# A change to a kernel

A Trainium2 kernel in Tile for eight cores. Each change is traced through the code before it is run; then its result is given, and at the end why.

## The inputs

From the reference program:

~~~python
kernel_name = 'mk_seq_postln_d1_jaxref_r4_920df3'
_drawn_inputs = setup_float32
def setup_float32(seed: int=0):
    np.random.seed(seed)
    _w = jnp.asarray
    def _L0_attn_setup():
        import jax, jax.numpy as jnp
        import numpy as np
        B, T, C, H = (2, 512, 256, 16)
        HS = C // H
        def _rope_cos_sin(t, hs):
            pos = jnp.arange(t, dtype=jnp.float32)[:, None]
            i = jnp.arange(1, hs // 2 + 1, dtype=jnp.float32)[None]
            theta = 1.0 / 10000.0 ** (2.0 * (i - 1.0) / hs)
            ang = pos * theta
            return (jnp.cos(ang), jnp.sin(ang))
        def _apply_rope(u, cos, sin):
            u2 = u.reshape(*u.shape[:-1], HS // 2, 2)
            x0, x1 = (u2[..., 0], u2[..., 1])
            c = cos[None, None]
            s = sin[None, None]
            r0 = x0 * c - x1 * s
            r1 = x0 * s + x1 * c
            return jnp.stack([r0, r1], axis=-1).reshape(u.shape)
        key = jax.random.key(0)
        ks = jax.random.split(key, 5)
        return {'x': jax.random.normal(ks[0], (B, T, C), dtype=jnp.float32), 'W_qkv': jax.random.normal(ks[1], (C, 3 * C), dtype=jnp.float32) * 0.02, 'b_qkv': jax.random.normal(ks[2], (3 * C,), dtype=jnp.float32) * 0.02, 'W_proj': jax.random.normal(ks[3], (C, C), dtype=jnp.float32) * 0.02, 'b_proj': jax.random.normal(ks[4], (C,), dtype=jnp.float32) * 0.02}
    _L0_attn_in = _L0_attn_setup()
    def _L0_ffn_setup():
        import jax, jax.numpy as jnp
        import numpy as np
        B, S, D = (4, 512, 256)
        E = 8
        DFF = 1024
        CAP_FACTOR = 1.25
        key = jax.random.key(0)
        ks = jax.random.split(key, 4)
        std_gate = float(np.sqrt(0.1 / D))
        inputs = jax.random.normal(ks[0], (B, S, D), dtype=jnp.float32)
        gate_w = jax.random.normal(ks[1], (E, D), dtype=jnp.float32) * std_gate
        w1 = jax.random.normal(ks[2], (E, D, DFF), dtype=jnp.float32) * (1.0 / np.sqrt(D))
        b1 = jnp.zeros((E, DFF), dtype=jnp.float32)
        w2 = jax.random.normal(ks[3], (E, DFF, D), dtype=jnp.float32) * (1.0 / np.sqrt(DFF))
        b2 = jnp.zeros((E, D), dtype=jnp.float32)
        return {'inputs': inputs, 'gate_w': gate_w, 'w1': w1, 'b1': b1, 'w2': w2, 'b2': b2}
    _L0_ffn_in = _L0_ffn_setup()
    _d = {'L0_attn_x': _L0_attn_in['x'], 'L0_attn_W_qkv': _L0_attn_in['W_qkv'], 'L0_attn_b_qkv': _L0_attn_in['b_qkv'], 'L0_attn_W_proj': _L0_attn_in['W_proj'], 'L0_attn_b_proj': _L0_attn_in['b_proj'], 'L0_ffn_gate_w': _L0_ffn_in['gate_w'], 'L0_ffn_w1': _L0_ffn_in['w1'], 'L0_ffn_b1': _L0_ffn_in['b1'], 'L0_ffn_w2': _L0_ffn_in['w2'], 'L0_ffn_b2': _L0_ffn_in['b2']}
    _x0 = _d['L0_attn_x']
    _d['L0_attn_x'] = jax.random.normal(jax.random.fold_in(jax.random.key(0), 1), (2, 2048, 256), dtype=_x0.dtype)
    del _x0
    return _d
def setup_float32(seed=0):
    import zlib
    import numpy as np
    out = dict(_drawn_inputs(seed))
    spreads = {'L0_ffn_b1': (0.0, 0.569), 'L0_ffn_b2': (0.0, 0.406)}
    factors = {'L0_attn_W_qkv': 6.14, 'L0_attn_b_qkv': 4.281, 'L0_attn_W_proj': 3.342}
    for name, (base, spread) in spreads.items():
        noise = np.random.default_rng([zlib.crc32(name.encode()), seed]).standard_normal(out[name].shape)
        drawn = base * np.exp(spread * noise) if base else spread * noise
        out[name] = jnp.asarray(drawn.astype(out[name].dtype))
    for name, factor in factors.items():
        out[name] = (out[name] * factor).astype(out[name].dtype)
    return out
def setup_inputs():
    return {k: jnp.asarray(v).astype(jnp.bfloat16) for k, v in setup_float32(0).items()}
~~~

## The kernel

This version passes the check below. Parts that the changes do not touch are left out, as marked.

~~~python
import contextlib
import numpy as np
import ml_dtypes
import concourse.bass as bass
import concourse.tile as tile
from concourse import mybir
from concourse.libnrt import PhysicalAddress, get_dma_mask_from_physical, logical_to_physical_core_id
F32 = mybir.dt.float32
BF = mybir.dt.bfloat16
H16 = mybir.dt.float16
U32 = mybir.dt.uint32
ALU = mybir.AluOpType
ACTF = mybir.ActivationFunctionType
AX = mybir.AxisListType
ALL = [list(range(8))]
T, C, NE, DFF, CAP = 2048, 256, 8, 1024, 640
# ... lines 17 to 24 left out
def _consts():
    p = np.arange(128)
    same = (p[:, None] // 32) == (p[None, :] // 32)
    fold = same & ((p[:, None] % 16) == (p[None, :] % 16))
    tri = p[None, :] >= p[:, None]
    strip = p[:, None] // 32 == np.arange(4)[None, :]
    bf = np.concatenate([np.eye(128), tri, np.ones((128, 128)), strip], 1).astype(ml_dtypes.bfloat16)
    iota = np.broadcast_to(np.arange(512)[None, :], (128, 512))
# ... lines 33 to 35 left out
    eoff = np.broadcast_to(SL * np.arange(8)[None, :] - 1, (128, 8))
    io8 = np.broadcast_to(np.arange(8)[None, :], (128, 8))
# ... lines 38 to 41 left out
    ang = t[None, :] * theta[:, None]
    cs = np.repeat(np.cos(ang), 2, axis=0)
    sn = np.repeat(np.sin(ang), 2, axis=0)
    tab = np.tile(np.concatenate([cs, sn], 0), (4, 1)).astype(np.float16)
    start = np.array([[128 * c, 1024 + 128 * c] for c in range(8)])
    lt = (start[None, None] < start.T[:, :, None, None].transpose(1, 0, 2, 3)).astype(np.float32).reshape(8, 32)
    tab32 = np.tile(np.concatenate([cs, sn], 0), (4, 1)).astype(np.float32)
    return bf, h16, f32, tab, lt, tab32
def kernel(tc, ins, outs):
    nc = tc.nc
    V, S, G, PE = nc.vector, nc.scalar, nc.gpsimd, nc.tensor
    x = ins["L0_attn_x"]
    out = outs[0]
    cb, ch, cf, ctab, clt, ctab32 = _consts()
    d_bf = nc.inline_tensor(cb, name="cst_bf")
    d_h = nc.inline_tensor(ch, name="cst_h")
    d_f = nc.inline_tensor(cf, name="cst_f")
    d_t = nc.inline_tensor(ctab, name="cst_t")
    d_t32 = nc.inline_tensor(ctab32, name="cst_t32")
    d_lt = nc.inline_tensor(clt, name="cst_lt")
    with contextlib.ExitStack() as st:
# ... lines 63 to 72 stand in the diff
            return p1.tile(shape, dt, name=name, tag="N")
        S.preload_act_table_set("natural_log_exp_and_others")
        kbf = cp.tile([128, 388], BF, name="kbf")
        kh = cp.tile([128, 384 + 512], H16, name="kh")
        kf = cp.tile([128, 128 + 4 + 4 + 8 + 8], F32, name="kf")
        tab = cp.tile([128, T], H16, name="tab")
        w = cp.tile([128, 2, 192], BF, name="w")
        wb = cp.tile([1, 192], BF, name="wb")
        xb = cp.tile([128, 16, 256], BF, name="xb", tag="A")
        def load_x(c):
            nc.sync.dma_start(out=xb[:, 4 * c:4 * c + 4, :],
                              in_=x[0, 512 * c:512 * c + 512, :].rearrange("(t p) d -> p t d", p=128))
        def load_tab(c):
            (nc.scalar if c == 0 else nc.sync).dma_start(out=tab[:, 512 * c:512 * c + 512], in_=d_t[:, 512 * c:512 * c + 512])
        nc.scalar.dma_start(out=kbf[:], in_=d_bf[:, :])
        load_x(0)
        nc.sync.dma_start(out=w[:], in_=ins["L0_attn_W_qkv"].rearrange("(k p) c -> p k c", p=128))
        nc.scalar.dma_start(out=wb[:], in_=ins["L0_attn_b_qkv"][:].unsqueeze(0))
        load_tab(0)
        nc.scalar.dma_start(out=kh[:], in_=d_h[:, :])
        wq = cp.tile([128, 2, 128], BF, name="wq")
        wk = cp.tile([128, 2, 128], BF, name="wk")
# ... lines 95 to 97 left out
        def strips(dst, src, o, copy, neg):
            sv = src.rearrange("p (m c) -> p m c", c=48)
            dv = dst.rearrange("p (m c) -> p m c", c=32)
            copy(out=dv[:, :, 0:16], in_=sv[:, :, o:o + 16])
# ... lines 102 to 104 left out
            copy(out=d2[:, :, :, 1], in_=s2[:, :, :, 0])
        def vneg(o_, i_):
            V.tensor_scalar(out=o_, in0=i_, scalar1=-1.0, scalar2=None, op0=ALU.mult)
        def sneg(o_, i_):
            S.activation(out=o_, in_=i_, func=ACTF.Copy, scale=-1.0)
        wf = w[:].rearrange("p k c -> p (k c)")
        strips(wk[:].rearrange("p k c -> p (k c)"), wf, 16, V.tensor_copy, vneg)
        strips(wq[:].rearrange("p k c -> p (k c)"), wf, 0, S.copy, sneg)
        S.copy(out=wvv[:].rearrange("p k (h c) -> p (k h) c", c=16), in_=wf.rearrange("p (m c) -> p m c", c=48)[:, :, 32:48])
# ... lines 114 to 117 left out
        identb, tri, onesb, strip = kbf[:, 0:128], kbf[:, 128:256], kbf[:, 256:384], kbf[:, 384:388]
# ... lines 119 to 126 left out
        nc.sync.dma_start(out=rows[:, 0:256], in_=ins["L0_attn_b_proj"][:].unsqueeze(0))
# ... lines 128 to 137 left out
        def load_expert(e, hold_back=False):
# ... lines 139 to 142 left out
        for e in range(3):
            load_expert(e)
        pid = nc.sync.partition_id()
        ltt = cp.tile([128, 32], F32, name="ltt")
        nc.sync.dma_start(out=ltt[:], in_=d_lt[bass.ds(pid, 1), :].broadcast_to([128, 32]))
# ... lines 148 to 150 left out
        tq = cp.tile([128, T], H16, name="tq")
        tk = cp.tile([128, T], H16, name="tk")
        kk = cp.tile([128, T], H16, name="kk")
        va = cp.tile([128, 16, 4, 32], H16, name="va")
        G.memset(va[:], 1.0)
        yn = cp.tile([128, T], H16, name="yn")
        def prep_x(c, tp=None):
            tp = pN([128, 2, 4, 128], BF, name="tp")[:] if tp is None else tp
            for k in range(2):
                for t in range(4):
                    PE.transpose(tp[:, k, t, :], xb[:, 4 * c + t, 128 * k:128 * k + 128], identb)
            if c == 0:
                V.tensor_copy(out=xT[:, 0, 0:512], in_=tp[:, 0].rearrange("p t q -> p (t q)"))
                S.copy(out=xT[:, 1, 0:512], in_=tp[:, 1].rearrange("p t q -> p (t q)"))
            else:
                V.tensor_copy(out=xT[:, :, 512 * c:512 * c + 512], in_=tp.rearrange("p k t q -> p k (t q)"))
        def prep_q(c, dst, ww, bi, q=None):
            cs, xs_ = slice(512 * c, 512 * c + 512), slice(512 * c, 512 * c + 512)
            q = pN([128, 512], name="q")[:] if q is None else q
            for k in range(2):
                PE.matmul(q, lhsT=ww[:, k, :], rhs=xT[:, k, xs_], start=k == 0, stop=k == 1)
            V.scalar_tensor_tensor(out=dst[:, cs], in0=q, scalar=bcol[:, bi:bi + 1], in1=tab[:, cs],
                                   op0=ALU.add, op1=ALU.mult)
        def prep_f(c, kf_=None, copy=V.tensor_copy):
            cs = slice(512 * c, 512 * c + 512)
            kf_ = pN([128, 512], name="kf_")[:] if kf_ is None else kf_
            PE.matmul(kf_, lhsT=fold, rhs=tk[:, cs], start=True, stop=True)
            copy(out=kk[:, cs], in_=kf_)
        def prep_v(c):
            vp = pN([128, 4, 64], name="vp")
            for t in range(4):
                ts = slice(512 * c + 128 * t, 512 * c + 128 * t + 128)
                for k in range(2):
                    PE.matmul(vp[:, t, :], lhsT=xT[:, k, ts], rhs=wvv[:, k, :], start=k == 0, stop=k == 1)
            V.tensor_tensor(out=va[:, 4 * c:4 * c + 4, :, 0:16],
                            in0=vp[:].rearrange("p t (h d) -> p t h d", d=16),
                            in1=bcol[:, 64:128].rearrange("p (h d) -> p h d", d=16).unsqueeze(1).broadcast_to([128, 4, 4, 16]),
                            op=ALU.add)
        bcol = cp.tile([128, 128], F32, name="bcol")
        def biases():
# ... lines 191 to 269 stand in the diff
            V.transpose(out=ot[:], in_=O[:])
            o3 = ot[:].rearrange("p (b r) -> p b r", r=32)
            rc = wp.tile([128, 16], F32, name="rc")
            V.reciprocal(out=rc[:], in_=o3[:, :, 16])
            yt = wp.tile([128, 512], H16, name="yt")
            V.tensor_tensor(out=yt[:].rearrange("p (b r) -> p b r", r=32), in0=o3,
                            in1=rc[:].unsqueeze(2).broadcast_to([128, 16, 32]), op=ALU.mult)
            V.transpose(out=yn[:, 512 * c:512 * c + 512], in_=yt[:])
        gT = cp.tile([128, 2, 8], BF, name="gT")
        ngs = cp.tile([128, 8], F32, name="ngs")
        xid = cp.tile([128, 2, 264], BF, name="xid")
        b1c = cp.tile([128, 8, 8], F32, name="b1c")
        G.memset(xid[:], 0.0)
        wT = wp.tile([128, 2, 4, 128], BF, name="wT")
        def setup_gate(i):
            if i == 0:
                tg = pN([128, 2, 8], BF, name="tg")
                for k in range(2):
                    PE.transpose(tg[:, k, :], gw[:, 128 * k:128 * k + 128], identb[0:8, 0:8])
                V.tensor_copy(out=gT[:], in_=tg[:])
# ... lines 290 to 292 left out
            if i == 1:
                tw = pN([128, 2, 4, 128], BF, name="tw")
# ... lines 295 to 298 left out
            if i == 2:
                gp = pN([128, 64], name="gp")
# ... lines 301 to 310 left out
                V.tensor_scalar(out=ngs[:], in0=gp[:, 32:40], scalar1=-1.0, scalar2=None, op0=ALU.mult)
                V.tensor_copy(out=rows[:, 256:264], in_=gp[0:1, 40:48])
                V.tensor_tensor(out=rows[:, 264:272], in0=gp[0:1, 40:48], in1=rows[:, 256:264], op=ALU.subtract)
        def setup_experts():
            tb = pN([128, 64], BF, name="tb")
# ... lines 316 to 319 left out
        def squares(c):
            cs = slice(512 * c, 512 * c + 512)
            for i, src in enumerate((tq, tk)):
                G.tensor_tensor(out=sq[:, i, cs], in0=src[:, cs], in1=src[:, cs], op=ALU.mult)
        def norms():
            np_ = pN([128, 2, 16, 4], name="np_")
# ... lines 326 to 330 left out
        def spread():
            mp_ = p1.tile([8, 2, 128], F32, name="mp_", tag="O")
            for i in range(2):
                PE.matmul(mp_[:, i, :], lhsT=m2[:, i:i + 1].broadcast_to([128, 8]), rhs=identf, start=True, stop=True)
            mps.append(mp_)
        def bound():
            m1 = wp.tile([8, 2], F32, name="m1")
            V.tensor_reduce(out=m1[:], in_=mps[0][:], axis=AX.X, op=ALU.max)
            V.tensor_tensor(out=cnt[:, 4:5], in0=m1[:, 0:1], in1=m1[:, 1:2], op=ALU.mult)
        xr = cp.tile([128, 8, 2, 2, 128], BF, name="xr")
        def send_x():
            with tc.collective(replica_groups=ALL, shared_outs=[xr[:]], sems=1) as cc:
                tot = 0
                xv = xT[:].rearrange("p k (h s f) -> p k h s f", h=2, s=8)
                for k in range(2):
                    for o in range(2):
                        tot += cc.remote_dma_broadcast_einops(xr[:, :, k, o, :], xv[:, k, o], remote_sem=cc.sems[0],
                                                              rearrange="R p S f -> S p R f")
                cc.wait_inc(cc.sems[0], tot, acquire=[xr[:]])
        recv = [cp.tile([128, 8, 128], H16, name=f"recv{o}") for o in range(2)]
        def send_y(o):
            with tc.collective(replica_groups=ALL, shared_outs=[recv[o][:]], sems=1) as cc:
                inc = cc.remote_dma_broadcast_einops(
                    recv[o][:], yn[:, 1024 * o:1024 * o + 1024].rearrange("p (s f) -> p s f", s=8),
                    remote_sem=cc.sems[0], rearrange="R p S f -> S p R f")
                cc.wait_inc(cc.sems[0], inc, acquire=[recv[o][:]])
        x1h = cp.tile([128, 2, 2, 256], H16, name="x1h")
# ... lines 358 to 364 left out
        def rstd_of(mv, n):
            r = small([128, n], F32, "rstd")
            S.activation(out=r[:], in_=mv[:, :, 1], func=ACTF.Ln, bias=eps[:])
            S.activation(out=r[:], in_=r[:], func=ACTF.Exp, scale=-0.5)
            return r
        x1s = cp.tile([128, 2, 2, 256], F32, name="x1s")
        def slow_attention():
# ... lines 372 to 380 left out
            V.tensor_tensor(out=negm, in0=tri, in1=identb, op=ALU.subtract)
            V.tensor_scalar(out=negm, in0=negm, scalar1=-1e30, scalar2=None, op0=ALU.mult)
            V.memset(yq, 0.0)
            for c in range(4):
                cs = slice(512 * c, 512 * c + 512)
# ... lines 386 to 388 left out
                for k in range(2):
                    tp = pN([128, 4, 128], BF, name="tps")
# ... lines 391 to 393 left out
                for dst, ww, bi in ((qs, wq, 0), (ks, wk, 1)):
                    pq_ = pN([128, 512], name="pq_")
                    for k in range(2):
                        PE.matmul(pq_[:], lhsT=ww[:, k, :], rhs=xs_[:, k, :], start=k == 0, stop=k == 1)
                    V.scalar_tensor_tensor(out=tt if bi else dst[:, cs], in0=pq_[:], scalar=bcol[:, bi:bi + 1], in1=t32,
                                           op0=ALU.add, op1=ALU.mult)
                pf = pN([128, 512], name="pf")
                PE.matmul(pf[:], lhsT=foldf, rhs=tt, start=True, stop=True)
                V.tensor_copy(out=ks[:, cs], in_=pf[:])
            for qt in range(16):
                nch, dcol = qt // 4 + 1, 128 * (qt % 4)
                for h in range(4):
                    hs = slice(32 * h, 32 * h + 32)
# ... lines 407 to 409 left out
                    for ch in range(nch):
                        wd = 512 if ch < nch - 1 else dcol + 128
                        sp = pt6.tile([128, 512], F32, name="sb")
                        sc.append((sp, wd))
                        PE.matmul(sp[:, 0:wd], lhsT=qs[hs, 128 * qt:128 * qt + 128], rhs=ks[hs, 512 * ch:512 * ch + wd],
                                  start=True, stop=True)
                        if ch == nch - 1:
                            V.tensor_tensor(out=sp[:, dcol:wd], in0=sp[:, dcol:wd], in1=negm, op=ALU.add)
                        V.tensor_reduce(out=m4[:, ch:ch + 1], in_=sp[:, 0:wd], axis=AX.X, op=ALU.max)
                    nm = wp.tile([128, 1], F32, name="nm")
                    V.tensor_reduce(out=nm[:], in_=m4[:, 0:nch], axis=AX.X, op=ALU.max)
                    V.tensor_scalar(out=nm[:], in0=nm[:], scalar1=-0.25, scalar2=None, op0=ALU.mult)
                    for ch, (sp, wd) in enumerate(sc):
                        S.activation(out=pb[:, 512 * ch:512 * ch + wd], in_=sp[:, 0:wd], func=ACTF.Exp, scale=0.25,
                                     bias=nm[:], accum_out=l4[:, ch:ch + 1])
# ... lines 425 to 427 left out
                    for j0 in range(0, qt + 1, 8):
                        n = min(8, qt + 1 - j0)
                        tp = pN([128, 8, 128], BF, name="tpp")
# ... lines 431 to 433 left out
                    yo = pN([128, 16], name="yo")
                    for j in range(qt + 1):
                        PE.matmul(yo[:], lhsT=pT[:, j, :], rhs=va[:, j, h, 0:16], start=j == 0, stop=j == qt)
                    V.tensor_scalar(out=yq[:, 32 * h:32 * h + 16], in0=yo[:], scalar1=ls[:], scalar2=None, op0=ALU.mult)
                yT = pN([128, 128], H16, name="yT")
# ... lines 439 to 441 left out
        def dense(m):
            o = m.o
            x1t = m.xs[:].rearrange("p k (b t) -> p k b t", b=4)
            tp = pN([128, 2, 2, 128], H16, name="tpd")
            for k in range(2):
                for b in range(2):
                    PE.transpose(tp[:, k, b, :], x1h[:, b, o, 128 * k:128 * k + 128], identh)
# ... lines 449 to 451 left out
            acc = [small([128, 264], F32, "z") for _ in range(2)]
            for b in range(2):
                pz = pN([128, 256], name="pz")
                PE.matmul(pz[:], lhsT=m.mT[:, b, :], rhs=b2r[:], start=True, stop=True)
                V.tensor_copy(out=acc[b][:, 0:256], in_=pz[:])
            for e in range(8):
                hts = []
                for i in range(4):
# ... lines 460 to 466 left out
                    V.tensor_tensor(out=hv, in0=hp[:].rearrange("p (j t) -> p j t", j=2),
                                    in1=b1c[:, e, 2 * i:2 * i + 2].unsqueeze(2).broadcast_to([128, 2, 256]), op=ALU.add)
                    V.tensor_scalar(out=hv, in0=hv, scalar1=0.0, scalar2=None, op0=ALU.max)
                    hts.append(hv)
                for b in range(2):
                    yp = pN([128, 256], name="ypd")
# ... lines 473 to 475 left out
                    V.scalar_tensor_tensor(out=acc[b][:, 0:256], in0=yp[:], scalar=mf[:, b, e:e + 1], in1=acc[b][:, 0:256],
                                           op0=ALU.mult, op1=ALU.add)
            return [acc[b][:, 0:256] for b in range(2)]
        class Moe:
            def __init__(self, o):
                self.o, self.tail = o, False
# ... lines 482 to 492 left out
            def proj_x(self, b, pj):
                self.pj[b] = pj
                PE.matmul(pj[:, 0:264], lhsT=onesb[0:1, :], rhs=rows[0:1, 0:264], start=True, stop=False)
                PE.matmul(pj[:, 256:264], lhsT=onesb[0:1, :], rhs=rows[0:1, 264:272], start=False, stop=False)
                for k in range(2):
                    PE.matmul(pj[:, 0:264], lhsT=xr[:, 4 * b, k, self.o, :], rhs=xid[:, k, :], start=False, stop=False)
            def proj_y(self, b):
                o, pj, mv = self.o, self.pj[b], self.mv
                for g in range(4):
                    PE.matmul(pj[:, 0:264], lhsT=recv[o][:, 4 * b + g, :], rhs=wpj[:, g, 0:264], start=False, stop=False)
                    PE.matmul(pj[:, 256:264], lhsT=recv[o][:, 4 * b + g, :], rhs=wpj[:, g, 264:272], start=False, stop=g == 3)
                if self.tail:
                    z = pj
                else:
                    z = small([128, 264], F32, "z")
                    V.tensor_copy(out=z[:], in_=pj[:, 0:264])
                    z = z[:]
                self.z[b] = z
                s6 = small([128, 6], F32, "s6")
                V.bn_stats(out=s6[:], in_=z[:, 0:256])
                V.bn_aggr(out=mv[:, b, :], in_=s6[:])
                V.scalar_tensor_tensor(out=self.lg[:, b, :], in0=ngs[:], scalar=mv[:, b, 0:1], in1=z[:, 256:264],
                                       op0=ALU.mult, op1=ALU.add)
                V.max_with_indices(out_max=self.mx[:, b, :], out_indices=self.ix[:, b, :], in_=self.lg[:, b, :])
            def normal(self, dst):
                for b in range(2):
                    if self.tail:
                        S.activation(out=dst[:, b, self.o, :], in_=self.z[b][:, 0:256], func=ACTF.Identity,
                                     scale=self.rstd[:, b:b + 1], bias=self.nmr[:, b:b + 1])
                    else:
                        V.tensor_scalar(out=dst[:, b, self.o, :], in0=self.z[b][:, 0:256], scalar1=self.mv[:, b, 0:1],
                                        scalar2=self.rstd[:, b:b + 1], op0=ALU.subtract, op1=ALU.mult)
            def gate1(self):
                o = self.o
                V.tensor_tensor(out=mask[:, :, o, :], in0=io8.unsqueeze(1).broadcast_to([128, 2, 8]),
                                in1=self.ix[:, :, 0:1].broadcast_to([128, 2, 8]), op=ALU.is_equal)
                self.rstd = rstd_of(self.mv, 2)
                if self.tail:
                    V.scalar_tensor_tensor(out=self.nmr[:], in0=self.mv[:, :, 0], scalar=-1.0, in1=self.rstd[:],
                                           op0=ALU.mult, op1=ALU.mult)
                self.soff = small([128, 2], F32, "soff")
                V.tensor_scalar(out=self.soff[:], in0=self.ix[:, :, 0], scalar1=float(SL), scalar2=-1.0, op0=ALU.mult, op1=ALU.add)
            def gate2(self):
                o = self.o
                ip = pN([128, 3, 2, 8], name="ip")
                mk = mask[:, :, o, :]
                PE.matmul(ip[:, 2], lhsT=tri, rhs=mk, start=True, stop=False)
                PE.matmul(ip[:, 2, 1], lhsT=onesb, rhs=mask[:, 0, o, :], start=False, stop=True)
                PE.matmul(ip[:, 0], lhsT=tri, rhs=mk, start=True, stop=True)
                for b in range(2):
                    PE.matmul(ip[0:8, 1, b, 0:1], lhsT=mask[:, b, o, :], rhs=onesb[:, 0:1], start=True, stop=True)
                tmp = small([128, 2, 8], F32, "tmp")
                for b in range(2):
                    V.scalar_tensor_tensor(out=tmp[:, b], in0=ip[:, 2, b], scalar=self.soff[:, b:b + 1], in1=mask[:, b, o, :],
                                           op0=ALU.add, op1=ALU.mult, accum_out=slot[:, b, o:o + 1])
                    V.tensor_scalar(out=self.oh[:, b, :], in0=iota, scalar1=slot[:, b, o:o + 1], scalar2=None, op0=ALU.is_equal)
                copy = S.copy if self.tail else V.tensor_copy
                copy(out=cnt[:, 0:4].rearrange("p (b o) -> p b o", b=2)[:, :, o], in_=ip[0:8, 1, :, 0])
                self.inc = small([128, 2, 8], F32, "inc")
                copy(out=self.inc[:], in_=ip[:, 0])
            def gate(self):
                self.gate1()
                self.normal(x1h)
                self.gate2()
            def dispatch(self, hf, dp):
                sl = slice(256 * hf, 256 * hf + 256)
                dv = dp.rearrange("p (k s) -> p k s", k=2)
                for k in range(2):
                    for b in range(2):
                        PE.matmul(dv[:, k, :], lhsT=x1h[:, b, self.o, 128 * k:128 * k + 128], rhs=self.oh[:, b, sl],
                                  start=b == 0, stop=b == 1)
                if self.tail:
                    V.tensor_copy(out=self.xs[:, 0, sl], in_=dv[:, 0])
                    S.copy(out=self.xs[:, 1, sl], in_=dv[:, 1])
                else:
                    V.tensor_copy(out=self.xs[:, :, sl], in_=dv)
            def shift(self):
                self.sh = small([128, 2, 8], F32, "sh")
                V.tensor_tensor(out=self.sh[:], in0=self.lg[:], in1=self.mx[:, :, 0:1].broadcast_to([128, 2, 8]), op=ALU.subtract)
            def exps(self):
                ex = small([128, 2, 8], F32, "ex")
                for b in range(2):
                    S.activation(out=ex[:, b, :], in_=self.sh[:, b, :], func=ACTF.Exp, scale=self.rstd[:, b:b + 1],
# ... lines 576 to 578 left out
            def prob(self):
                self.normal(x1s)
                self.shift()
                self.exps()
                self.invert()
            def routes(self):
                o = self.o
                dg = small([128, 2, 128], H16, "dg")
                for b in range(2):
                    G.tensor_scalar(out=dg[:, b, :], in0=identh, scalar1=slot[:, b, o:o + 1], scalar2=None, op0=ALU.mult)
                sp2 = pN([128, 512], name="sp2")
                mp = sp2[0:8, 256:384].bitcast(BF).rearrange("p (b t) -> p b t", b=2)
                for b in range(2):
                    PE.transpose(mp[:, b, :], mask[:, b, o, :], identb)
                PE.matmul(sp2[:, 0:256], lhsT=onesh, rhs=dg[:].rearrange("p t q -> p (t q)"), start=True, stop=True)
                srow = small([128, 256], H16, "srow")
                copy = S.copy if self.tail else V.tensor_copy
                copy(out=srow[:], in_=sp2[:, 0:256])
                copy(out=self.mT[:], in_=mp)
                for q in range(4):
                    G.tensor_scalar(out=self.ohT[:, q, :], in0=srow[:], scalar1=iop[:, q:q + 1], scalar2=None, op0=ALU.is_equal)
                G.tensor_tensor(out=self.inc[:], in0=self.inc[:], in1=mask[:, :, o, :], op=ALU.mult)
                V.tensor_reduce(out=rl[:, :, o], in_=self.inc[:], axis=AX.X, op=ALU.add)
# ... lines 602 to 607 left out
            def up_ev(self, e, eng):
                hp = self.hp.pop(e)
                hT = self.hT[e] = pp.tile([128, 8, SL], BF, name="hT")
                if eng == "s":
                    for f in range(8):
                        S.activation(out=hT[:, f, :], in_=hp[:, f, :], func=ACTF.Relu, bias=b1c[:, e, f:f + 1])
                    return
                V.tensor_tensor(out=hT[:], in0=hp, in1=b1c[:, e, :].unsqueeze(2).broadcast_to([128, 8, SL]), op=ALU.add)
                if eng == "v":
                    V.tensor_scalar(out=hT[:], in0=hT[:], scalar1=0.0, scalar2=None, op0=ALU.max)
                else:
                    S.activation(out=hT[:], in_=hT[:], func=ACTF.Relu)
            def up(self, e, hp):
                self.up_mm(e, hp)
                self.up_ev(e, "v")
            def down(self, q, yp, part=None):
                for k in range(8) if part is None else range(4 * part, 4 * part + 4):
                    for i in range(2):
                        PE.matmul(yp[SL * i:SL * i + SL, 0:256], lhsT=self.hT[2 * q + i][:, k, :], rhs=w2[:, 2 * q + i, k, :],
                                  start=k == 0, stop=k == 7)
                if part != 0:
                    (S.copy if self.tail else V.tensor_copy)(out=self.ys[:, q, :], in_=yp[:, 0:256])
            def combine(self, b, ap_, part=None):
                if part != 1:
                    PE.matmul(ap_, lhsT=self.mT[:, b, :], rhs=b2r[:], start=True, stop=False)
                    self.aps.append(ap_)
                for q in range(4) if part is None else ((0, 1), (2, 3))[part]:
# ... lines 635 to 639 left out
        def send_counts():
            with tc.collective(replica_groups=ALL, shared_outs=[call[:]], sems=1) as cc:
                inc = cc.remote_dma_broadcast_einops(call[:], cnt[:], remote_sem=cc.sems[0],
                                                     repeat="R p f -> S p R f")
                cc.wait_inc(cc.sems[0], inc, acquire=[call[:]])
        def bases():
# ... lines 646 to 648 left out
            for q in range(2):
                V.tensor_tensor(out=wt[:, q], in0=cv, in1=lv[:, q].unsqueeze(1).broadcast_to([8, 2, 8, 2]), op=ALU.mult)
# ... lines 651 to 653 left out
            V.tensor_tensor(out=sm[:, 0:2, 1], in0=sm[:, 0:2, 1], in1=sm[:, 2, 0:1].broadcast_to([8, 2]), op=ALU.add)
            V.tensor_scalar(out=base[:].rearrange("p b o -> p o b"), in0=sm[:, 0:2, :], scalar1=1000.0, scalar2=None, op0=ALU.min)
        def ranks(m):
            o = m.o
            rp = pN([128, 512], name="rp")
# ... lines 659 to 661 left out
            V.scalar_tensor_tensor(out=rk[:, :, o], in0=rk[:, :, o], scalar=float(CAP) + 0.5, in1=pr[:, :, o],
                                   op0=ALU.is_lt, op1=ALU.mult)
# ... lines 664 to 679 left out
        class Finish:
            def __init__(self, o, aps):
                self.o, self.aps, self.z, self.mv, self.rstd = o, aps, [], [], []
            def sums(self, b):
                o = self.o
                z = small([128, 256], F32, "zf")
                V.scalar_tensor_tensor(out=z[:], in0=self.aps[b], scalar=rk[:, b, o:o + 1], in1=x1s[:, b, o, :], op0=ALU.mult, op1=ALU.add)
                self.z.append(z)
            def stats(self, b):
# ... lines 689 to 692 left out
                self.mv.append(mv)
                self.rstd.append(rstd_of(mv, 1))
            def norm(self, b, eng=V):
                if eng is S:
                    nmr = small([128, 1], F32, "nmrf")
                    V.scalar_tensor_tensor(out=nmr[:], in0=self.mv[b][:, 0, 0:1], scalar=-1.0, in1=self.rstd[b][:], op0=ALU.mult, op1=ALU.mult)
                    S.activation(out=fo[:, b, self.o, :], in_=self.z[b][:], func=ACTF.Identity, scale=self.rstd[b][:], bias=nmr[:])
                    return
                V.tensor_scalar(out=fo[:, b, self.o, :], in0=self.z[b][:], scalar1=self.mv[b][:, 0, 0:1], scalar2=self.rstd[b][:],
                                op0=ALU.subtract, op1=ALU.mult)
# ... lines 703 to 706 left out
                for b in range(2):
                    self.sums(b)
                    self.stats(b)
                    self.norm(b)
                self.store()
        def nbank():
            return pN([128, 512], name="nb")[:]
        def obank():
            return p1.tile([128, 512], F32, name="ob", tag="O")[:]
        def warm(ps_, n):
            for _ in range(n):
                PE.matmul(ps_, lhsT=onesb, rhs=w1[:, 0, 0, 0:512], start=True, stop=True)
        P = lambda f, *a: (lambda: f(*a))
        first_prep()
        A, B = Moe(0), Moe(1)
        hold = {}
        def held(key, f):
            hold[key] = nbank()
            return f(hold[key])
        with tc.manual_schedule(engines={mybir.EngineType.PE}):
# ... lines 727 to 748 stand in the diff
            A.tail = B.tail = True
            def bank(i):
                return pt.tile([128, 512], F32, name="bk", tag=f"b{i}")[:]
            with tc.manual_schedule(engines={mybir.EngineType.DVE, mybir.EngineType.Activation}):
                normalise(3, chunks[3].O)
                send_y(1)
                for b in range(2):
                    B.proj_x(b, bank(b))
                A.up_mm(6, bank(2))
                A.up_mm(7, bank(3))
                A.up_ev(6, "s")
                A.up_ev(7, "v")
                warm(bank(4), 1)
                A.down(2, bank(5))
                B.proj_y(0)
                B.proj_y(1)
                B.gate1()
                spread()
                A.down(3, bank(4))
                B.normal(x1h)
                B.gate2()
                t = bank(3)
                A.combine(0, t[:, 0:256])
                A.combine(1, t[:, 256:512])
# ... lines 773 to 775 left out
                B.dispatch(0, bank(4))
                B.dispatch(1, bank(5))
                B.up_mm(0, bank(2))
                B.up_mm(1, obank())
                B.normal(x1s)
# ... lines 781 to 786 left out
                B.routes()
                B.up_ev(3, "s")
                B.down(0, bank(4))
                ranks(A)
                fa = Finish(0, A.aps)
# ... lines 792 to 800 left out
                B.down(1, obank())
# ... lines 802 to 805 left out
                B.down(2, bank(4))
# ... lines 807 to 813 left out
                B.down(3, bank(5))
# ... lines 815 to 823 left out
                gp1 = pN([1, 8], name="gp1")
# ... lines 825 to 837 left out
        tail.close()
        pt6 = st.enter_context(tc.psum_pool(name="pt6", bufs=6))
        flag = nc.values_load(gi[:], min_val=0, max_val=1)
        with tc.If(flag < 1):
            slow_attention()
            for o in range(2):
                send_y(o)
# ... lines 845 to 847 left out
            for m in ms:
                m.tail = True
                for b in range(2):
                    m.proj_x(b, pt6.tile([128, 512], F32, name="sb")[:])
                m.proj_y(0)
                m.proj_y(1)
                m.gate()
                m.prob()
                m.routes()
# ... lines 857 to 861 left out
~~~

## The check

Each version is built for the chip and then run in the instruction-level simulator with its race detector on. The run must end, and the outputs must be finite and agree with the reference within bounds. A version can fail by a data race, a semaphore race, a deadlock, NaN or inf, wrong values, a read of memory that it has not written, or a refusal by the build. The simulator fills memory that was never written with NaN and refuses most reads of bytes that still belong to an earlier tile. Tile gives a tile its slot at its first write; tiles of one tag take their slots in the order in which the code first writes them, while other ready work may be reordered; a deadlock over slots is found when the kernel is built.

## Change 1, to the kernel above

~~~diff
--- before.py
+++ after.py
@@ -63,10 +63,10 @@
         cp = st.enter_context(tc.sbuf_pool(name="cp", bufs=1))
         wp = st.enter_context(tc.sbuf_pool(name="wp", bufs=2))
         pp = st.enter_context(tc.sbuf_pool(name="pp", bufs=6))
-        pq = st.enter_context(tc.sbuf_pool(name="pq", bufs=7))
+        pq = st.enter_context(tc.sbuf_pool(name="pq", bufs=5))
         p1 = st.enter_context(tc.psum_pool(name="p1", bufs=1))
         late = contextlib.ExitStack()
-        ps = late.enter_context(tc.psum_pool(name="ps", bufs=3))
+        ps = late.enter_context(tc.psum_pool(name="ps", bufs=2))
         def pS(shape, dt=F32, name="pS"):
             return ps.tile(shape, dt, name=name, tag="S")
         def pN(shape, dt=F32, name="pN"):
@@ -191,79 +191,79 @@
             strips(bqk[:, 0, :], wb[:], 0, V.tensor_copy, vneg)
             strips(bqk[:, 1, :], wb[:], 16, V.tensor_copy, vneg)
             V.tensor_copy(out=bvv[:].rearrange("p (h c) -> p h c", c=16), in_=wb[:].rearrange("p (h c) -> p h c", c=48)[:, :, 32:48])
-            bps = pN([128, 512], name="bps")
+            bps = p1.tile([128, 512], F32, name="bps", tag="O")
             PE.matmul(bps[:, 0:1], lhsT=bqk[:, 0, :], rhs=onesb[0:1, 0:1], start=True, stop=True)
             PE.matmul(bps[:, 1:2], lhsT=bqk[:, 1, :], rhs=onesb[0:1, 0:1], start=True, stop=True)
             PE.matmul(bps[:, 64:128], lhsT=onesb[0:1, :], rhs=bvv[:], start=True, stop=True)
             V.tensor_copy(out=bcol[:, 0:2], in_=bps[:, 0:2])
             V.tensor_copy(out=bcol[:, 64:128], in_=bps[:, 64:128])
         def first_prep():
-            tps = pS([128, 2, 1024], BF, name="tps")
-            qk = [pS([128, 2, 512], name="qk") for _ in range(2)]
-            t4 = tps[:].rearrange("p a (k t q) -> p a k t q", k=2, t=4)
-            prep_x(0, t4[:, 0])
+            t1, t2 = (pS([128, 3, 512], name="t1") for _ in range(2))
+            prep_x(0)
             biases()
-            prep_q(0, tk, wk, 1, qk[0][:, 0, :])
-            prep_q(0, tq, wq, 0, qk[1][:, 0, :])
-            prep_f(0, qk[0][:, 1, :], S.copy)
+            prep_q(0, tk, wk, 1, t1[:, 0, :])
+            prep_q(0, tq, wq, 0, t2[:, 0, :])
+            prep_f(0, t1[:, 1, :], S.copy)
             prep_v(0)
         class Chunk:
             def __init__(self, c):
                 self.c, self.O, self.n = c, None, 4 * c + 3
-            def segs(self, k):
+            def units(self):
                 d = 4 * self.c
-                if k <= d:
-                    return [(k, 0, 512, 0)], 512
-                if k == d + 1:
-                    return [(d + 1, 128, 384, 0), (d + 3, 384, 128, 384)], 512
-                return [(d + 2, 256, 256, 0)], 256
-            def score(self, k):
-                c, d = self.c, 4 * self.c
-                segs, wd = self.segs(k)
-                sps = [pS([128, 2, 512], name="sp") for _ in range(2)]
+                for k in range(d + 1):
+                    for h in range(4):
+                        yield self, k, [(h, k, 0, 512, 0)]
                 for h in range(4):
-                    hs = slice(32 * h, 32 * h + 32)
-                    for (j, qo, wid, col) in segs:
-                        q0 = 512 * c + qo
-                        PE.matmul(sps[h // 2][:, h % 2, col:col + wid], lhsT=kk[hs, 128 * j:128 * j + 128],
-                                  rhs=tq[hs, q0:q0 + wid], start=True, stop=True)
-                pts = []
-                for sp in sps:
-                    pt = pq.tile([128, 2, 512], BF, name="pt")
-                    S.activation(out=pt[:, :, 0:wd], in_=sp[:, :, 0:wd], func=ACTF.Exp, scale=0.25)
-                    for (j, qo, wid, col) in segs:
-                        if j >= d:
-                            m = pt[:, :, col:col + 128]
-                            V.tensor_tensor(out=m, in0=m, in1=tri.unsqueeze(1).broadcast_to([128, 2, 128]), op=ALU.mult)
-                    pts.append(pt)
-                return pts
-            def value(self, k, pts):
-                if self.O is None:
-                    self.O = p1.tile([128, 512], F32, name="O", tag="O")
-                segs, _ = self.segs(k)
-                for (j, qo, wid, col) in segs:
-                    for h in range(4):
-                        PE.matmul(self.O[32 * h:32 * h + 32, qo:qo + wid], lhsT=va[:, j, h, :],
-                                  rhs=pts[h // 2][:, h % 2, col:col + wid], start=k == 0, stop=k == self.n - 1)
-                if k == self.n - 1 and self.c < 3:
-                    with tc.high_priority():
-                        normalise(self.c, self.O)
+                    yield self, d + 1, [(h, d + 1, 128, 384, 0), (h, d + 3, 384, 128, 384)]
+                for h in (0, 2):
+                    yield self, d + 2, [(h + i, d + 2, 256, 256, 256 * i) for i in range(2)]
+        def score(group):
+            sp = pS([128, 3, 512], name="sp")
+            n = len(group)
+            for u, (ch, k, segs) in enumerate(group):
+                for (h, j, qo, wid, col) in segs:
+                    hs, q0 = slice(32 * h, 32 * h + 32), 512 * ch.c + qo
+                    PE.matmul(sp[:, u, col:col + wid], lhsT=kk[hs, 128 * j:128 * j + 128], rhs=tq[hs, q0:q0 + wid],
+                              start=True, stop=True)
+            pt_ = pq.tile([128, 3, 512], BF, name="pt")
+            S.activation(out=pt_[:, 0:n], in_=sp[:, 0:n], func=ACTF.Exp, scale=0.25)
+            u = 0
+            while u < n:
+                ch, k, segs = group[u]
+                e = u
+                while e < n and group[e][0] is ch and group[e][1] == k:
+                    e += 1
+                for (h, j, qo, wid, col) in segs:
+                    if j >= 4 * ch.c:
+                        m = pt_[:, u:e, col:col + 128]
+                        V.tensor_tensor(out=m, in0=m, in1=tri.unsqueeze(1).broadcast_to([128, e - u, 128]), op=ALU.mult)
+                u = e
+            return pt_
+        def value(group, pt_, after):
+            for u, (ch, k, segs) in enumerate(group):
+                if ch.O is None:
+                    ch.O = p1.tile([128, 512], F32, name="O", tag="O")
+                for (h, j, qo, wid, col) in segs:
+                    PE.matmul(ch.O[32 * h:32 * h + 32, qo:qo + wid], lhsT=va[:, j, h, :], rhs=pt_[:, u, col:col + wid],
+                              start=k == 0, stop=k == ch.n - 1)
+                if k == ch.n - 1 and segs[0][0] == 2:
+                    if ch.c < 3:
+                        with tc.high_priority():
+                            normalise(ch.c, ch.O)
+                    for f in after.get(ch.c, ()):
+                        f()
         def attention(chunks, aux, pre, after):
-            steps = [(ch, k) for ch in chunks for k in range(ch.n)]
+            us = [u for ch in chunks for u in ch.units()]
+            groups = [us[i:i + 3] for i in range(0, len(us), 3)]
             pend = []
-            for i in range(len(steps) + 2):
-                if i < len(steps):
-                    ch, k = steps[i]
-                    pend.append((ch, k, ch.score(k)))
-                for f in pre.get(i, ()):
+            for g in range(len(groups) + 3):
+                if g < len(groups):
+                    pend.append((groups[g], score(groups[g])))
+                for f in pre.get(g, ()):
                     f()
-                if i >= 2:
-                    ch, k, pts = pend.pop(0)
-                    ch.value(k, pts)
-                    if k == ch.n - 1:
-                        for f in after.get(ch.c, ()):
-                            f()
-                for f in aux.get(i, ()):
+                if g >= 3:
+                    value(*pend.pop(0), after)
+                for f in aux.get(g, ()):
                     f()
         def normalise(c, O):
             ot = wp.tile([128, 512], F32, name="ot")
@@ -727,22 +727,24 @@
             chunks = [Chunk(c) for c in range(4)]
             attention(chunks, {
                 0: [P(prep_x, 1)], 1: [P(prep_q, 1, tq, wq, 0)], 2: [P(prep_q, 1, tk, wk, 1)], 3: [P(prep_f, 1)],
-                4: [P(prep_v, 1)], 5: [P(prep_x, 2)], 6: [P(prep_q, 2, tq, wq, 0)], 7: [P(prep_x, 3), send_x],
-                8: [P(prep_q, 2, tk, wk, 1), P(squares, 0)], 9: [P(prep_f, 2), P(squares, 1)], 10: [P(prep_v, 2)],
-                11: [P(setup_gate, 1)], 12: [P(setup_gate, 2)], 13: [P(prep_q, 3, tq, wq, 0), P(squares, 2)],
+                4: [P(prep_x, 2)], 5: [P(prep_v, 1)], 6: [P(prep_x, 3), send_x], 7: [P(prep_q, 2, tq, wq, 0)],
+                8: [P(prep_q, 2, tk, wk, 1), P(squares, 0)], 9: [P(prep_f, 2), P(squares, 1)],
+                10: [P(setup_gate, 1)], 11: [P(setup_gate, 2)], 12: [P(prep_q, 3, tq, wq, 0), P(squares, 2)], 13: [P(prep_v, 2)],
                 14: [P(prep_q, 3, tk, wk, 1), P(squares, 3)] + [P(load_expert, e, True) for e in range(3, 8)],
-                15: [lambda: A.proj_x(0, nbank())], 16: [lambda: A.proj_y(0)],
-                17: [lambda: A.proj_x(1, nbank())], 18: [lambda: A.proj_y(1), lambda: A.gate1(), lambda: A.normal(x1h)],
-                19: [P(prep_f, 3)], 20: [lambda: A.gate2()],
-                22: [lambda: A.dispatch(0, nbank())], 23: [lambda: A.dispatch(1, nbank()), lambda: A.prob()], 24: [P(prep_v, 3)],
-                25: [lambda: A.up(0, nbank())], 26: [lambda: A.up(1, nbank())],
-                27: [lambda: held(0, lambda t: A.down(0, t, 0))], 28: [lambda: A.down(0, hold[0], 1)],
-                29: [lambda: A.up(2, nbank())], 30: [lambda: A.up(3, nbank())],
-                31: [lambda: held(1, lambda t: A.down(1, t, 0))], 32: [lambda: A.down(1, hold[1], 1)],
-                33: [lambda: A.up(4, nbank())], 34: [lambda: A.up(5, nbank())],
-                35: [norms], 36: [lambda: setattr(A, "tail", True), lambda: A.routes(), lambda: warm(pS([128, 2, 512])[:, 0], 2)],
-                37: [lambda: warm(pS([128, 2, 512])[:, 0], 1)],
-            }, {5: [setup_experts], 11: [P(setup_gate, 0)]}, {1: [P(send_y, 0)]})
+                15: [P(prep_f, 3)], 16: [P(prep_v, 3)],
+                18: [lambda: A.proj_x(0, nbank())], 19: [lambda: A.proj_y(0)],
+                20: [lambda: A.proj_x(1, nbank())], 21: [lambda: A.proj_y(1), lambda: A.gate1(), lambda: A.normal(x1h)],
+                23: [lambda: A.gate2()],
+                25: [lambda: A.dispatch(0, nbank())], 26: [lambda: A.dispatch(1, nbank()), lambda: A.prob()],
+                28: [lambda: A.up(0, nbank())], 29: [lambda: A.up(1, nbank())],
+                31: [lambda: held(0, lambda t: A.down(0, t, 0))], 32: [lambda: A.down(0, hold[0], 1)],
+                34: [lambda: A.up(2, nbank())], 35: [lambda: A.up(3, nbank())],
+                37: [lambda: held(1, lambda t: A.down(1, t, 0))], 38: [lambda: A.down(1, hold[1], 1)],
+                40: [lambda: A.up(4, nbank())], 41: [lambda: A.up(5, nbank())],
+                43: [norms],
+                46: [lambda: setattr(A, "tail", True), lambda: A.routes(), lambda: warm(pS([128, 3, 512])[:, 0], 2)],
+                47: [lambda: warm(pS([128, 3, 512])[:, 0], 1)],
+            }, {4: [setup_experts], 10: [P(setup_gate, 0)]}, {1: [P(send_y, 0)]})
             late.close()
             tail = contextlib.ExitStack()
             pt = tail.enter_context(tc.psum_pool(name="pt", bufs=1))
~~~

### Trace

1. Hunks in order.
 - Pools: `pq` goes 7 → 5 buffers and `ps` 3 → 2; the `S` tag becomes three banks per slot.
 - `biases`: `bps` moves from tag `N` to tag `O` of `p1`.
 - `first_prep`: transposes go through tag `N`; `t1` and `t2` are `[128,3,512]` F32 tiles of tag `S`.
 - `Chunk`/`score`/`value`: work is cut into units of 512 columns, three to a group, with one `sp` (three banks), one `pt_` `[128,3,512]` BF and one exp per group.
 - `attention`: the lag between score and value is 3 groups. Normalise and `after` move into `value`.
 - The call: aux indices are re-timed, and the warm tiles become `[128,3,512]`.

2. Space. PSUM: an `sp` is 3·512·4 = 6144 bytes, three banks; two slots make 6 banks, and tags `N` and `O` add one each, for 8 of 8. After `late.close()` the `pt` pool takes six tags of one bank. SBUF: `pq` goes from 7·2048 = 14336 to 5·3072 = 15360 bytes per partition, 1 KiB more. The full SBUF total cannot be formed from the printed lines.

3. Unit counts. Chunk c yields 4(4c+1)+4+2 = 16c+10 units: 10, 26, 42, 58, total 136. Groups: 46, the last with n=1. The loop runs g = 0..48, so `value` of group 45 comes at g=48, and aux keys up to 47 are all reached.

4. Does exp read unwritten PSUM? Unit k≤d writes columns 0:512. Unit d+1 writes 0:384 and 384:512. Unit d+2 writes 0:256 and 256:512. `sp[:, 0:n]` covers written units only, with n=1 in group 45. The read spans three banks, and the Trainium skill states that trn2 may read several banks in one instruction.

5. Masks. For a run of one chunk and one k, `group[u]`'s segs stand for the run. At k=d, column 0; at d+1, columns 0 and 384; at d+2, columns 0 and 256. For d+2 both units have the same two columns, so `pt_[:, u:e, col:col+128]` hits every triangle. In group 2 (units 6, 7, 8) the runs are u=0..1 with k=1 and u=2 with k=2. The values are right.

6. O accumulation. `start=k == 0` writes all 512 columns of head h's own quadrant, once. Later units add. The condition `k == ch.n - 1 and segs[0][0] == 2` picks the last unit of the chunk (n-1 = 4c+2 = d+2). Group 3 holds unit 9 of chunk 0 and units 10, 11 of chunk 1; `normalise(0)` is issued before the new `O` tile's first write, and that write waits for the transpose out of the old tile. `bps` precedes `O(0)` on the same tag and is released by its two bcol copies. No cycle appears.

7. Inputs before reads. Chunk 1 scores start in group 3; `prep_x(1)` and its tq are at aux 0 and 1. Its kk is first needed at unit 26, group 8; `prep_f(1)` is at 3. va of chunk 1 is read at g=11; `prep_v(1)` is at 5. Chunk 2 starts at unit 36, group 12, with tq at 7; its kk is needed at unit 68, group 22, and is made at 9; va is read at 25 and made at 13. Chunk 3 starts at unit 78, group 26, with tq at 12; kk is needed at group 42 and made at 15, and va is made at 16. `send_x` at 6 follows `prep_x(3)` in the same list. Chunk 1 ends with unit 35, group 11, valued at g=14, so `send_y(0)` precedes `proj_y(0)` at 19. Every read has its writer.

8. Slots. At g, `score(g)` needs the `S` slot of group g-2, so exp(g-2). That exp needs the `pt` slot of group g-7, whose `value` ran at g-4. Live `pt_` tiles number four of five. Tag `N` holds `pj` from 18 to 19 and from 20 to 21, and `hold` from 31 to 32 and from 37 to 38; no `pN` comes between. Nothing here deadlocks.

9. Which PE writes share a bank? In the removed code the destination was `sps[h // 2][:, h % 2, col:col + wid]`: four heads went to four different banks, and two segments in one bank always came from the same head. In the new code ordinary units also have one h per bank u. The last pair is different: `yield self, d + 2, [(h + i, d + 2, 256, 256, 256 * i) for i in range(2)]`. Two heads now go into one bank.

10. Run that unit for chunk 0. Unit 8 is u=2 of group 2. Its first matmul has `lhsT=kk[0:32, 256:384]`, `rhs=tq[0:32, 256:512]` and output `sp[:, 2, 0:256]`. The next has `kk[32:64, ...]`, `tq[32:64, ...]` and output `sp[:, 2, 256:512]`. Both have K=32, in row tiles 0 and 32, and both write all 128 partitions of bank 2 of the slot. They are adjacent on PE.

11. Is there an order between them? Matmuls complete in program order, but that does not stop overlap: the Trainium skill's TensorE page says matmuls of different row tiles run concurrently, about 4 ns apart, while a 256-column one streams for over 100 ns. The skill's PSUM page says that different row tiles may not access one bank at the same time, that software must synchronise them, and that such writes into one bank × quadrant raise a collision (error at four or more fp32 columns). Disjoint columns do not help.

12. Does anything close it? No instruction sits between the two matmuls, and no other engine touches that bank between them. Tile gives two TensorE instructions of one tile queue order only, which is not enough across row tiles. Neither `tc.manual_schedule` on PE nor `start=True` adds a wait. The suspicion stands, and it recurs in unit 9 (heads 2 and 3, group 3 u=0) and in every later chunk.

13. Other sharing. `value` writes `ch.O[32 * h:32 * h + 32]` with K=128, which makes column tiles, and those may share a bank. `bps` takes K=1 operands, all from row 0. `t1` keeps q and kf_ in different banks. None of these repeats the fault.

14. Weighing. Arithmetic, masks, slots and read order all hold on the printed lines. The one fault is two row tiles writing one PSUM bank unordered, first met in group 2, on every schedule since PE order is fixed. The forecast is a data race by PSUM bank conflict; the remaining doubt is whether the detector models row-tile overlap.

Verdict before the run: it fails with a data race (chance of passing: 17 in 100).

### Result

The version failed with a data race.

~~~text
concourse.bass_interp.WorkerRaceCondition: Worker process crashed during simulation: 1 (exit code 1), 2 (exit code 1), 3 (exit code 1), 4 (exit code 1), 5 (exit code 1), 6 (exit code 1), 7 (exit code 1), 8 (exit code 1)
Worker 1 raised bass_rust.PsumBankConflict: PSUM bank conflict (core 0): PE WRITE(sp_303) and the earlier PE WRITE(sp_303) both use PSUM bank 7, partitions 0-31, and nothing orders them: the earlier instruction is PE instruction #94 and engine PE is only synchronized with PE instructions through #70. PSUM collision: two Tensor Engine matmuls from different row tiles (stationary operands at SBUF partitions 0 and 32, tiling mode 32x128) write the same PSUM bank quadrant (partitions 0-127 and 0-127) without ordering. The PE array runs different row tiles of one tiling mode concurrently; on trn2 t [cut]
Prior Instruction I-308 :  PE Matmult out=[dt.float32@sp_303_set+1024:[[1536, 128], [1, 256]]] in=[dt.float16@tq_176_set+256:[[2048, 32], [1, 256]], dt.float16@kk_178_set+256:[[2048, 32], [1, 128]]] start_tensor_calc=True stop_tensor_calc=True tile_size=(32, 128) tile_position=(0, 0) ldweights=False  layer=timed_kernel
Current Instruction I-309 :  PE Matmult out=[dt.float32@sp_303_set+1280:[[1536, 128], [1, 256]]] in=[dt.float16@tq_176_set+65792:[[2048, 32], [1, 256]], dt.float16@kk_178_set+65792:[[2048, 32], [1, 128]]] start_tensor_calc=True stop_tensor_calc=True tile_size=(32, 128) tile_position=(32, 0) ldweights=False  update:S[PE_88]+=6 layer=timed_kernel
Prior Instruction Traceback:
File "kernel.py", line 728, in kernel
attention(chunks, {
File "kernel.py", line 261, in attention
pend.append((groups[g], score(groups[g])))
File "kernel.py", line 226, in score
PE.matmul(sp[:, u, col:col + wid], lhsT=kk[hs, 128 * j:128 * j + 128], rhs=tq[hs, q0:q0 + wid],
~~~

## Trying a fix

Steps 9 to 12 found this fault. The message's I-308 and I-309 are unit 8 of chunk 0: heads 0 and 1 at tile positions (0, 0) and (32, 0), outputs `sp_303_set+1024` and `+1280`, both in bank 7, with PE synchronised only through #70. The message is cut at "on trn2 t".

~~~diff
--- before.py
+++ after.py
@@ -216,6 +216,6 @@
                 for h in range(4):
                     yield self, d + 1, [(h, d + 1, 128, 384, 0), (h, d + 3, 384, 128, 384)]
-                for h in (0, 2):
-                    yield self, d + 2, [(h + i, d + 2, 256, 256, 256 * i) for i in range(2)]
+                for h in range(4):
+                    yield self, d + 2, [(h, d + 2, 256, 256, 256)]
         def score(group):
             sp = pS([128, 3, 512], name="sp")
@@ -223,6 +223,7 @@
             for u, (ch, k, segs) in enumerate(group):
                 for (h, j, qo, wid, col) in segs:
-                    hs, q0 = slice(32 * h, 32 * h + 32), 512 * ch.c + qo
-                    PE.matmul(sp[:, u, col:col + wid], lhsT=kk[hs, 128 * j:128 * j + 128], rhs=tq[hs, q0:q0 + wid],
+                    hs, q1 = slice(32 * h, 32 * h + 32), 512 * ch.c + qo + wid
+                    lo = 0 if k == ch.n - 1 else col
+                    PE.matmul(sp[:, u, lo:col + wid], lhsT=kk[hs, 128 * j:128 * j + 128], rhs=tq[hs, q1 - (col + wid - lo):q1],
                               start=True, stop=True)
             pt_ = pq.tile([128, 3, 512], BF, name="pt")
@@ -247,5 +248,5 @@
                     PE.matmul(ch.O[32 * h:32 * h + 32, qo:qo + wid], lhsT=va[:, j, h, :], rhs=pt_[:, u, col:col + wid],
                               start=k == 0, stop=k == ch.n - 1)
-                if k == ch.n - 1 and segs[0][0] == 2:
+                if k == ch.n - 1 and segs[0][0] == 3:
                     if ch.c < 3:
                         with tc.high_priority():
~~~

Each bank of `sp` now belongs to one head, and the last unit's matmul fills all 512 columns, so exp reads only written PSUM; value uses columns 256:512. Units become 12, 28, 44 and 60, 144 in 48 groups. Chunk 1 is valued by g=16, before `proj_y(0)` at 19. The warm tile at 46 now precedes score 47, but only needs the slot of group 45. The main risk is a second fault hidden by this early stop. Chance of passing: 84 in 100.

The patched version read memory that it had not written, or went out of bounds.

~~~text
concourse.bass_interp.WorkerFailure: Worker process crashed during simulation: 1 (exit code 1), 2 (exit code 1), 3 (exit code 1), 4 (exit code 1), 5 (exit code 1), 6 (exit code 1), 7 (exit code 1), 8 (exit code 1)
Worker 1 raised RuntimeError: Attempt to read data for sbuf tensor recv0_192 (id: 43) accessed memory that's uninitialized
(The other workers' errors are in this exception's `raised`, and on stderr.)
~~~

### A second try, on top of the first

The first fault is gone: no bank conflict is reported. The run shows another fault, brought out by the first patch's longer unit list. The message names `recv0_192`, read before it is written. Chunk 1 now ends with unit 39 in group 13, so `send_y(0)`, the printed writer of `recv[0]`, comes at g=16, where change 1 had g=14. `proj_y(0)` at 19 still follows it. At 14 stands `load_expert(e, True)`, which change 1 ran just after `send_y(0)` and which now precedes it. Its lines are left out, but `hold_back` likely reads `recv[0]` to delay the weight loads, and so finds nothing written. A repair can put those five calls after the send. Key 16 runs after `value` of group 13, and well before expert 3 is used at 35.

~~~diff
--- before.py
+++ after.py
@@ -732,6 +732,6 @@
                 8: [P(prep_q, 2, tk, wk, 1), P(squares, 0)], 9: [P(prep_f, 2), P(squares, 1)],
                 10: [P(setup_gate, 1)], 11: [P(setup_gate, 2)], 12: [P(prep_q, 3, tq, wq, 0), P(squares, 2)], 13: [P(prep_v, 2)],
-                14: [P(prep_q, 3, tk, wk, 1), P(squares, 3)] + [P(load_expert, e, True) for e in range(3, 8)],
-                15: [P(prep_f, 3)], 16: [P(prep_v, 3)],
+                14: [P(prep_q, 3, tk, wk, 1), P(squares, 3)],
+                15: [P(prep_f, 3)], 16: [P(prep_v, 3)] + [P(load_expert, e, True) for e in range(3, 8)],
                 18: [lambda: A.proj_x(0, nbank())], 19: [lambda: A.proj_y(0)],
                 20: [lambda: A.proj_x(1, nbank())], 21: [lambda: A.proj_y(1), lambda: A.gate1(), lambda: A.normal(x1h)],
~~~

In iteration 16 `value` issues `normalise(1)` and `send_y(0)` before the aux list, so a held-back load that reads `recv[0]` now follows its writer and waits for the count. No tile, slot or PSUM bank changes, and experts 3 to 7 are still loaded before `up(3)` at 35. The risk is that the reader inferred from the left-out lines is not the one that failed, or that a later fault was hidden. Chance of passing: 84 in 100.

The patched version passed the check.

The run confirms that the d+2 bank conflict and the unwritten read of `recv0` are both gone; the patched version was not run on a chip. That `load_expert` reads `recv[0]` remains a guess at left-out lines, though moving it alone ended that failure. The patch cures the fault but gives up the two-head packing: 144 units replace 136, and half of each d+2 unit's 512 score columns are computed and never used.

## Why change 1 failed

The rule is that matmuls of different row tiles of one tiling mode may not write one PSUM bank quadrant without an order between them. It comes from the Trainium skill's PSUM page. Before the change, `sps[h // 2][:, h % 2, ...]` gave each head its own bank.

The fault is real on a chip: the page measures error 1004 for such writes at four or more fp32 columns, and here there are 256.

The second fault is one of trace order. A buffer filled by a collective holds nothing from that send for a reader that the code issues before the send, since the wait binds this core's later accesses, not its earlier ones. When units are added, every entry of the index-keyed `aux` list that relies on `after` has to be checked again. Change 1 still had `send_y(0)` and the held-back loads in iteration 14, in the right order; two more units in each of chunks 0 and 1 moved only the send.

The trace in hindsight. Steps 9 to 11 decided it: they picked out the d+2 pair, ran it as unit 8, and applied the row-tile rule. Recounted for change 1: 10+26+42+58 = 136 units, 46 groups, and `pq` at 15360 bytes against 14336 all hold.

Step 1 slips in one point: it says that normalise moves into `value`, but the removed `value` already called `normalise`, and only the `after` calls moved there. Step 14's doubt, whether the detector models row-tile overlap, is settled: it does. Step 2 could not total SBUF, and step 13 takes `bqk` and `bvv` from lines whose tiles are not printed.

Step 7 places `send_y(0)` at g=14 but checks it only against `proj_y(0)`. The held-back `load_expert` calls in the aux list of that same iteration had no slack, and the first repair overran them. The patched version puts them at 16.

To carry over. When score matmuls with K=32 operands at different start partitions are repacked, check that each PSUM bank quadrant receives only one row tile's writes unless something orders them; disjoint columns and PE queue order do not suffice. When the repair changes the number of units, recheck every call placed by loop index against the sends that move with the units.
